# First-layer contraction cut into three pieces and spread over the tensor engine's step, with a deeper ring for plain products

A Trainium2 kernel in raw Bass, reviewed for correctness before it was run.

## The reference

~~~python
import numpy as np
import jax
import jax.numpy as jnp
def _softmax(x, axis=-1):
    return jax.nn.softmax(x, axis=axis)
def _gelu(x):
    return jax.nn.gelu(x, approximate=True)
def _silu(x):
    return jax.nn.silu(x)
def _sigmoid(x):
    return jax.nn.sigmoid(x)
def _layernorm(x, axis=-1, eps=1e-05):
    m = jnp.mean(x, axis=axis, keepdims=True)
    v = jnp.var(x, axis=axis, keepdims=True)
    return (x - m) / jnp.sqrt(v + eps)
def _scatter_add(tgt, idx, src, axis=0):
    return tgt.at[idx].add(src)
def _segment_sum(src, seg, n):
    return jax.ops.segment_sum(src, seg, n)
kernel_name = 'mk_dlrm_tower_d1_rec_r8_556bc9'
def setup_inputs(seed: int=0):
    np.random.seed(seed)
    _w = jnp.asarray
    def _rec_inputs():
        import jax
        import jax.numpy as jnp
        _tk = jax.random.key(seed)
        dense_ctx = jax.random.normal(jax.random.fold_in(_tk, 190), (2048, 16), jnp.float32)
        ids = jnp.stack([jax.random.randint(jax.random.fold_in(_tk, 200 + f), (2048,), 0, v, jnp.int32) for f, v in enumerate([12500, 12500, 125000, 1250, 125000, 1000, 12500, 12500, 125000, 1000, 1250, 1250, 125000, 125000, 12500, 12500, 1250, 1000, 1250, 12500, 12500, 1000, 125000, 1250, 125000, 1000, 1250, 1000, 1250, 1000, 12500, 125000, 1250, 1000, 12500, 1000, 1000, 1250, 1250])], axis=1)
        tbl_0 = 0.05 * jax.random.normal(jax.random.fold_in(_tk, 500 + 0), (12500, 16), jnp.float32)
        tbl_1 = 0.05 * jax.random.normal(jax.random.fold_in(_tk, 500 + 1), (12500, 16), jnp.float32)
        tbl_2 = 0.05 * jax.random.normal(jax.random.fold_in(_tk, 500 + 2), (125000, 16), jnp.float32)
        tbl_3 = 0.05 * jax.random.normal(jax.random.fold_in(_tk, 500 + 3), (1250, 16), jnp.float32)
        tbl_4 = 0.05 * jax.random.normal(jax.random.fold_in(_tk, 500 + 4), (125000, 16), jnp.float32)
        tbl_5 = 0.05 * jax.random.normal(jax.random.fold_in(_tk, 500 + 5), (1000, 16), jnp.float32)
        tbl_6 = 0.05 * jax.random.normal(jax.random.fold_in(_tk, 500 + 6), (12500, 16), jnp.float32)
        tbl_7 = 0.05 * jax.random.normal(jax.random.fold_in(_tk, 500 + 7), (12500, 16), jnp.float32)
        tbl_8 = 0.05 * jax.random.normal(jax.random.fold_in(_tk, 500 + 8), (125000, 16), jnp.float32)
        tbl_9 = 0.05 * jax.random.normal(jax.random.fold_in(_tk, 500 + 9), (1000, 16), jnp.float32)
        tbl_10 = 0.05 * jax.random.normal(jax.random.fold_in(_tk, 500 + 10), (1250, 16), jnp.float32)
        tbl_11 = 0.05 * jax.random.normal(jax.random.fold_in(_tk, 500 + 11), (1250, 16), jnp.float32)
        tbl_12 = 0.05 * jax.random.normal(jax.random.fold_in(_tk, 500 + 12), (125000, 16), jnp.float32)
        tbl_13 = 0.05 * jax.random.normal(jax.random.fold_in(_tk, 500 + 13), (125000, 16), jnp.float32)
        tbl_14 = 0.05 * jax.random.normal(jax.random.fold_in(_tk, 500 + 14), (12500, 16), jnp.float32)
        tbl_15 = 0.05 * jax.random.normal(jax.random.fold_in(_tk, 500 + 15), (12500, 16), jnp.float32)
        tbl_16 = 0.05 * jax.random.normal(jax.random.fold_in(_tk, 500 + 16), (1250, 16), jnp.float32)
        tbl_17 = 0.05 * jax.random.normal(jax.random.fold_in(_tk, 500 + 17), (1000, 16), jnp.float32)
        tbl_18 = 0.05 * jax.random.normal(jax.random.fold_in(_tk, 500 + 18), (1250, 16), jnp.float32)
        tbl_19 = 0.05 * jax.random.normal(jax.random.fold_in(_tk, 500 + 19), (12500, 16), jnp.float32)
        tbl_20 = 0.05 * jax.random.normal(jax.random.fold_in(_tk, 500 + 20), (12500, 16), jnp.float32)
        tbl_21 = 0.05 * jax.random.normal(jax.random.fold_in(_tk, 500 + 21), (1000, 16), jnp.float32)
        tbl_22 = 0.05 * jax.random.normal(jax.random.fold_in(_tk, 500 + 22), (125000, 16), jnp.float32)
        tbl_23 = 0.05 * jax.random.normal(jax.random.fold_in(_tk, 500 + 23), (1250, 16), jnp.float32)
        tbl_24 = 0.05 * jax.random.normal(jax.random.fold_in(_tk, 500 + 24), (125000, 16), jnp.float32)
        tbl_25 = 0.05 * jax.random.normal(jax.random.fold_in(_tk, 500 + 25), (1000, 16), jnp.float32)
        tbl_26 = 0.05 * jax.random.normal(jax.random.fold_in(_tk, 500 + 26), (1250, 16), jnp.float32)
        tbl_27 = 0.05 * jax.random.normal(jax.random.fold_in(_tk, 500 + 27), (1000, 16), jnp.float32)
        tbl_28 = 0.05 * jax.random.normal(jax.random.fold_in(_tk, 500 + 28), (1250, 16), jnp.float32)
        tbl_29 = 0.05 * jax.random.normal(jax.random.fold_in(_tk, 500 + 29), (1000, 16), jnp.float32)
        tbl_30 = 0.05 * jax.random.normal(jax.random.fold_in(_tk, 500 + 30), (12500, 16), jnp.float32)
        tbl_31 = 0.05 * jax.random.normal(jax.random.fold_in(_tk, 500 + 31), (125000, 16), jnp.float32)
        tbl_32 = 0.05 * jax.random.normal(jax.random.fold_in(_tk, 500 + 32), (1250, 16), jnp.float32)
        tbl_33 = 0.05 * jax.random.normal(jax.random.fold_in(_tk, 500 + 33), (1000, 16), jnp.float32)
        tbl_34 = 0.05 * jax.random.normal(jax.random.fold_in(_tk, 500 + 34), (12500, 16), jnp.float32)
        tbl_35 = 0.05 * jax.random.normal(jax.random.fold_in(_tk, 500 + 35), (1000, 16), jnp.float32)
        tbl_36 = 0.05 * jax.random.normal(jax.random.fold_in(_tk, 500 + 36), (1000, 16), jnp.float32)
        tbl_37 = 0.05 * jax.random.normal(jax.random.fold_in(_tk, 500 + 37), (1250, 16), jnp.float32)
        tbl_38 = 0.05 * jax.random.normal(jax.random.fold_in(_tk, 500 + 38), (1250, 16), jnp.float32)
        _rk = jax.random.fold_in(_tk, 7)
        W_top1 = 0.0606339 * jax.random.normal(jax.random.fold_in(_tk, 801), (272, 512), jnp.float32)
        W_top2 = 0.0441942 * jax.random.normal(jax.random.fold_in(_tk, 802), (512, 256), jnp.float32)
        W_top3 = 0.0625 * jax.random.normal(jax.random.fold_in(_tk, 803), (256, 1), jnp.float32)
        b_top1 = jnp.zeros((512,), jnp.float32)
        b_top2 = jnp.zeros((256,), jnp.float32)
        return (dense_ctx, ids, tbl_0, tbl_1, tbl_2, tbl_3, tbl_4, tbl_5, tbl_6, tbl_7, tbl_8, tbl_9, tbl_10, tbl_11, tbl_12, tbl_13, tbl_14, tbl_15, tbl_16, tbl_17, tbl_18, tbl_19, tbl_20, tbl_21, tbl_22, tbl_23, tbl_24, tbl_25, tbl_26, tbl_27, tbl_28, tbl_29, tbl_30, tbl_31, tbl_32, tbl_33, tbl_34, tbl_35, tbl_36, tbl_37, tbl_38, W_top1, b_top1, W_top2, b_top2, W_top3)
    dense_ctx, ids, tbl_0, tbl_1, tbl_2, tbl_3, tbl_4, tbl_5, tbl_6, tbl_7, tbl_8, tbl_9, tbl_10, tbl_11, tbl_12, tbl_13, tbl_14, tbl_15, tbl_16, tbl_17, tbl_18, tbl_19, tbl_20, tbl_21, tbl_22, tbl_23, tbl_24, tbl_25, tbl_26, tbl_27, tbl_28, tbl_29, tbl_30, tbl_31, tbl_32, tbl_33, tbl_34, tbl_35, tbl_36, tbl_37, tbl_38, W_top1, b_top1, W_top2, b_top2, W_top3 = _rec_inputs()
    def _L0_rec_setup():
        import jax, jax.numpy as jnp
        import numpy as np
        B, F0, D = (256, 39, 16)
        LAYER_SIZES = [128, 128, 128]
        key = jax.random.key(seed)
        ks = jax.random.split(key, 1 + 2 * len(LAYER_SIZES))
        inputs = jax.random.normal(ks[0], (B, F0, D), dtype=jnp.float32)
        out = {'inputs': inputs}
        field_nums = [F0]
        for i, size in enumerate(LAYER_SIZES):
            fk = field_nums[-1]
            fan_in = F0 * fk
            scale = np.sqrt(2.0 / (fan_in + size)).astype(np.float32)
            out[f'w{i}'] = jax.random.normal(ks[1 + 2 * i], (F0, fk, size), dtype=jnp.float32) * scale
            out[f'b{i}'] = jnp.zeros((size,), dtype=jnp.float32)
            field_nums.append(size // 2)
        return out
    _L0_rec_all = _L0_rec_setup()
    _L0_rec_in = {k: v for k, v in _L0_rec_all.items() if k in ('w0', 'w1', 'w2', 'b0', 'b1', 'b2')}
    del _L0_rec_all
    return {'dense_ctx': dense_ctx, 'ids': ids, 'tbl_0': tbl_0, 'tbl_1': tbl_1, 'tbl_2': tbl_2, 'tbl_3': tbl_3, 'tbl_4': tbl_4, 'tbl_5': tbl_5, 'tbl_6': tbl_6, 'tbl_7': tbl_7, 'tbl_8': tbl_8, 'tbl_9': tbl_9, 'tbl_10': tbl_10, 'tbl_11': tbl_11, 'tbl_12': tbl_12, 'tbl_13': tbl_13, 'tbl_14': tbl_14, 'tbl_15': tbl_15, 'tbl_16': tbl_16, 'tbl_17': tbl_17, 'tbl_18': tbl_18, 'tbl_19': tbl_19, 'tbl_20': tbl_20, 'tbl_21': tbl_21, 'tbl_22': tbl_22, 'tbl_23': tbl_23, 'tbl_24': tbl_24, 'tbl_25': tbl_25, 'tbl_26': tbl_26, 'tbl_27': tbl_27, 'tbl_28': tbl_28, 'tbl_29': tbl_29, 'tbl_30': tbl_30, 'tbl_31': tbl_31, 'tbl_32': tbl_32, 'tbl_33': tbl_33, 'tbl_34': tbl_34, 'tbl_35': tbl_35, 'tbl_36': tbl_36, 'tbl_37': tbl_37, 'tbl_38': tbl_38, 'W_top1': W_top1, 'b_top1': b_top1, 'W_top2': W_top2, 'b_top2': b_top2, 'W_top3': W_top3, 'L0_rec_w0': _L0_rec_in['w0'], 'L0_rec_w1': _L0_rec_in['w1'], 'L0_rec_w2': _L0_rec_in['w2'], 'L0_rec_b0': _L0_rec_in['b0'], 'L0_rec_b1': _L0_rec_in['b1'], 'L0_rec_b2': _L0_rec_in['b2']}
def reference(dense_ctx, ids, tbl_0, tbl_1, tbl_2, tbl_3, tbl_4, tbl_5, tbl_6, tbl_7, tbl_8, tbl_9, tbl_10, tbl_11, tbl_12, tbl_13, tbl_14, tbl_15, tbl_16, tbl_17, tbl_18, tbl_19, tbl_20, tbl_21, tbl_22, tbl_23, tbl_24, tbl_25, tbl_26, tbl_27, tbl_28, tbl_29, tbl_30, tbl_31, tbl_32, tbl_33, tbl_34, tbl_35, tbl_36, tbl_37, tbl_38, W_top1, b_top1, W_top2, b_top2, W_top3, L0_rec_w0, L0_rec_w1, L0_rec_w2, L0_rec_b0, L0_rec_b1, L0_rec_b2):
    import jax
    import jax.numpy as jnp
    def _L0_rec_ref(inputs, w0, w1, w2, b0, b1, b2):
        import jax, jax.numpy as jnp
        import numpy as np
        B, F0, D = (256, 39, 16)
        LAYER_SIZES = [128, 128, 128]
        x0 = inputs
        xk = inputs
        params = [(w0, b0), (w1, b1), (w2, b2)]
        n_layers = len(params)
        direct = []
        for idx, (W, b) in enumerate(params):
            z = jnp.einsum('bhd,bkd,hks->bsd', x0, xk, W) + b[None, :, None]
            z = jax.nn.relu(z)
            if idx != n_layers - 1:
                half = z.shape[1] // 2
                xk = z[:, :half, :]
                direct.append(z[:, half:, :])
            else:
                direct.append(z)
        logit = jnp.sum(jnp.concatenate(direct, axis=1), axis=-1)
        return logit
    e = jnp.stack([tbl_0[ids[:, 0]], tbl_1[ids[:, 1]], tbl_2[ids[:, 2]], tbl_3[ids[:, 3]], tbl_4[ids[:, 4]], tbl_5[ids[:, 5]], tbl_6[ids[:, 6]], tbl_7[ids[:, 7]], tbl_8[ids[:, 8]], tbl_9[ids[:, 9]], tbl_10[ids[:, 10]], tbl_11[ids[:, 11]], tbl_12[ids[:, 12]], tbl_13[ids[:, 13]], tbl_14[ids[:, 14]], tbl_15[ids[:, 15]], tbl_16[ids[:, 16]], tbl_17[ids[:, 17]], tbl_18[ids[:, 18]], tbl_19[ids[:, 19]], tbl_20[ids[:, 20]], tbl_21[ids[:, 21]], tbl_22[ids[:, 22]], tbl_23[ids[:, 23]], tbl_24[ids[:, 24]], tbl_25[ids[:, 25]], tbl_26[ids[:, 26]], tbl_27[ids[:, 27]], tbl_28[ids[:, 28]], tbl_29[ids[:, 29]], tbl_30[ids[:, 30]], tbl_31[ids[:, 31]], tbl_32[ids[:, 32]], tbl_33[ids[:, 33]], tbl_34[ids[:, 34]], tbl_35[ids[:, 35]], tbl_36[ids[:, 36]], tbl_37[ids[:, 37]], tbl_38[ids[:, 38]]], axis=1)
    z = _L0_rec_ref(e, L0_rec_w0, L0_rec_w1, L0_rec_w2, L0_rec_b0, L0_rec_b1, L0_rec_b2)
    z = z.reshape(z.shape[0], -1)
    h = jnp.concatenate([z, dense_ctx], axis=1)
    h = jnp.maximum(h @ W_top1 + b_top1, 0.0)
    h = jnp.maximum(h @ W_top2 + b_top2, 0.0)
    y = h @ W_top3
    return y
_drawn_inputs = setup_inputs
def setup_inputs(seed=0):
    import zlib
    import numpy as np
    out = dict(_drawn_inputs(seed))
    spreads = {'b_top1': (0.0, 2.0),
     'b_top2': (0.0, 2.0),
     'L0_rec_b0': (0.0, 0.348),
     'L0_rec_b1': (0.0, 0.53),
     'L0_rec_b2': (0.0, 0.8)}
    factors = {'tbl_0': 8.0,
     'tbl_1': 8.0,
     'tbl_2': 8.0,
     'tbl_3': 8.0,
     'tbl_4': 8.0,
     'tbl_5': 8.0,
     'tbl_6': 8.0,
     'tbl_7': 8.0,
     'tbl_8': 8.0,
     'tbl_9': 8.0,
     'tbl_10': 8.0,
     'tbl_11': 8.0,
     'tbl_12': 8.0,
     'tbl_13': 8.0,
     'tbl_14': 8.0,
     'tbl_15': 8.0,
     'tbl_16': 8.0,
     'tbl_17': 8.0,
     'tbl_18': 8.0,
     'tbl_19': 8.0,
     'tbl_20': 8.0,
     'tbl_21': 8.0,
     'tbl_22': 8.0,
     'tbl_23': 8.0,
     'tbl_24': 8.0,
     'tbl_25': 8.0,
     'tbl_26': 8.0,
     'tbl_27': 8.0,
     'tbl_28': 8.0,
     'tbl_29': 8.0,
     'tbl_30': 8.0,
     'tbl_31': 8.0,
     'tbl_32': 8.0,
     'tbl_33': 8.0,
     'tbl_34': 8.0,
     'tbl_35': 8.0,
     'tbl_36': 8.0,
     'tbl_37': 8.0,
     'tbl_38': 8.0,
     'L0_rec_w0': 8.0,
     'L0_rec_w1': 6.198,
     'L0_rec_w2': 4.842,
     'dense_ctx': 8.0}
    for name, (base, spread) in spreads.items():
        noise = np.random.default_rng([zlib.crc32(name.encode()), seed]).standard_normal(out[name].shape)
        drawn = base * np.exp(spread * noise) if base else spread * noise
        out[name] = jnp.asarray(drawn.astype(out[name].dtype))
    for name, factor in factors.items():
        out[name] = (out[name] * factor).astype(out[name].dtype)
    return out
~~~

## The kernel before

This version passed the check below.

~~~python
from contextlib import ExitStack
import concourse.bass as bass
from concourse import mybir
def cin_tower(nc: bass.Bass, ids, tables, dense, w_cin0, w_cin1, w_cin2, b_cin, w_top1, b_top1, w_top2, b_top2,
              w_top3, y_out):
    fp32 = mybir.dt.float32
    fp32r = mybir.dt.float32r
    int32 = mybir.dt.int32
    ALU = mybir.AluOpType
    ACT = mybir.ActivationFunctionType
    P = 128
    BATCH, FIELDS = ids.shape
    DIM = tables[0].shape[1]
    NDENSE = dense.shape[1]
    BLOCKS = BATCH // P
    TILES = 4
    TD = DIM // TILES
    COLS = TD * P
    HALF = 64
    C0 = w_cin0.shape[2]
    U0 = 3
    R0 = U0 * FIELDS
    C1 = w_cin1.shape[1]
    WRAP = U0 * (C0 - 1) + U0 - 1 + FIELDS
    H1 = w_top1.shape[1]
    H2 = w_top2.shape[1]
    S, L = True, False
    UNITS0 = [(L, 0, 4, 0), (L, 4, 3, 0)]
    UNITS1 = [(S, 0, 2, 0), (S, 2, 2, 0), (L, 16, 2, 0), (S, 4, 2, 0), (L, 18, 1, 1), (S, 6, 2, 0), (L, 14, 2, 0),
              (S, 8, 2, 0), (S, 10, 2, 0), (L, 12, 2, 0)]
    UNITS2A = [(S, 0, 2, 0), (L, 14, 2, 0), (S, 2, 2, 0), (L, 16, 2, 0), (S, 4, 2, 0), (L, 18, 1, 1)]
    UNITS2B = [(S, 6, 2, 0), (L, 10, 2, 0), (S, 8, 2, 0), (L, 12, 2, 0)]
    LATE = slice(6, 14)
    UNITS = [UNITS0, UNITS1, UNITS2A + UNITS2B]
    CHUNKS = [C0, C1, C1]
    SPLIT_CHUNKS = [sum(n for split, _, n, _ in u if split) for u in UNITS]
    ROWS = [R0, P, P]
    ORDER = ((2, UNITS2A), (1, UNITS1), (2, UNITS2B))
    P_RING, S_RING = 2, 2
    SPLIT_N, PLAIN_N = 2, 2
    def count(split, *pieces):
        return sum(unit[0] == split for n in pieces for unit in ORDER[n][1])
    assert count(S, 0, 1, 2) * TILES % S_RING == 0 and count(L, 0, 1, 2) * TILES % P_RING == 0
    x_dram = nc.dram_tensor("x_transposed", [BLOCKS, WRAP, DIM * P], fp32)
    s_dram = nc.dram_tensor("direct_sums", [BLOCKS, P, 2, P], fp32)
    ctx = ExitStack()
    with ctx:
        def sb(name, shape, dt=fp32):
            return ctx.enter_context(nc.sbuf_tensor(name, shape, dt))
        def ps(name):
            return ctx.enter_context(nc.psum_tensor(name, [P, 512], fp32))
        def sem(name):
            return ctx.enter_context(nc.semaphore(name))
        w = [sb(f"w{n}", [P, CHUNKS[n] - SPLIT_CHUNKS[n], P]) for n in range(3)]
        w_hi = [None] + [sb(f"w{n}_hi", [P, SPLIT_CHUNKS[n], P], fp32r) for n in (1, 2)]
        w_lo = [None] + [sb(f"w{n}_lo", [P, SPLIT_CHUNKS[n], P], fp32r) for n in (1, 2)]
        bias = sb("bias", [P, 3])
        ident = sb("ident", [P, P])
        ids_sb = sb("ids_sb", [P, BLOCKS, FIELDS], int32)
        idx = sb("idx", [P, FIELDS], int32)
        emb = sb("emb", [P, FIELDS, DIM])
        xT = sb("xT", [2 * FIELDS, DIM * P // 2])
        x3 = sb("x3", [P, COLS])
        xroll = sb("xroll", [P, C0, COLS])
        xbc = sb("xbc", [P, 2, C1, COLS])
        prod0 = sb("prod0", [P, C0, COLS])
        prod = sb("prod", [P, P_RING, PLAIN_N, COLS])
        sprod = sb("sprod", [P, S_RING, SPLIT_N, COLS])
        p_hi = sb("p_hi", [P, S_RING, SPLIT_N, COLS], fp32r)
        p_lo = sb("p_lo", [P, S_RING, SPLIT_N, COLS], fp32r)
        d01 = sb("d01", [P, TILES, COLS])
        d2 = sb("d2", [P, TILES, COLS])
        s_blk = sb("s_blk", [P, 2, P])
        staged, at = [None], 0
        for n in (1, 2):
            staged.append(xbc[:, 1, :, :].rearrange("p c n -> p (c n)")[:, at * P:(at + SPLIT_CHUNKS[n]) * P]
                          .rearrange("p (c s) -> p c s", s=P))
            at += SPLIT_CHUNKS[n]
        w0_swapped = xbc[:, 1, :, :].rearrange("p c n -> p (c n)")[:, at * P:(at + C0) * P]\
            .rearrange("p (c s) -> p c s", s=P)
        wt1 = xbc[:, 0, 0:2, :]
        wt1d = xbc[0:NDENSE, 0, 2, :]
        wt2 = xbc[:, 0, 3:5, :].rearrange("p a (b n) -> p (a b) n", n=H2)
        wt3 = xbc[:, 0, 5, 0:2]
        bt1 = xbc[:, 0, 5, 2:6]
        bt2 = xbc[:, 0, 5, 6:8]
        dn = xbc[:, 0, 5, 8:8 + BLOCKS * NDENSE].rearrange("p (i n) -> p i n", n=NDENSE)
        dnT = xbc[0:NDENSE, 0, 6:10, :].rearrange("p a n -> p (a n)")
        s01 = xbc[:, 0, 10:14, :].rearrange("p a n -> p (a n)")
        s2 = xbc[:, 0, 14:18, :].rearrange("p a n -> p (a n)")
        h1 = d2
        h2 = prod[:, 0, :, :]
        y_sb = d01[0:1, :, :].rearrange("p a n -> p (a n)")
        z = [ps("z0"), ps("z1"), ps("z2")]
        tp = [ps("tp0"), ps("tp1")]
        xk1, xk2 = ps("xk1"), [ps("xk2_0"), ps("xk2_1")]
        ph = [xk1, *xk2]
        ids_in = sem("ids_in")
        w_in = sem("w_in")
        ident_ok = sem("ident_ok")
        w0_ready = sem("w0_ready")
        w_hi_ready = sem("w_hi_ready")
        w_lo_ready = sem("w_lo_ready")
        idx_ready = sem("idx_ready")
        gathered = sem("gathered")
        transposed = sem("transposed")
        xT_ready = sem("xT_ready")
        xT_saved = sem("xT_saved")
        l0_in = sem("l0_in")
        early_in = [sem("early_in0"), sem("early_in1")]
        late_in = [sem("late_in0"), sem("late_in1")]
        l0_ready = sem("l0_ready")
        l0_used = sem("l0_used")
        plain_ready = sem("plain_ready")
        plain_used = sem("plain_used")
        sprod_ready = sem("sprod_ready")
        hi_ready = sem("hi_ready")
        lo_ready = sem("lo_ready")
        split_used = sem("split_used")
        s_saved = sem("s_saved")
        z_read = [sem("z0_read"), sem("z1_read"), sem("z2_read")]
        xk_ready = [sem("xk1_ready"), sem("xk2_ready")]
        folds = sem("folds")
        ident_zero = sem("ident_zero")
        mlp_in = sem("mlp_in")
        s_in = sem("s_in")
        dnT_ps = sem("dnT_ps")
        dnT_ready = sem("dnT_ready")
        h1_ps = sem("h1_ps")
        h1_ready = sem("h1_ready")
        h2_ps = sem("h2_ps")
        h2_ready = sem("h2_ready")
        y_ps = sem("y_ps")
        y_ready = sem("y_ready")
        y_out_done = sem("y_out_done")
        block = ctx.enter_context(nc.Block())
        L0_LOADS = 2 * U0
        EARLY_LOADS, LATE_LOADS = 4, 2
        XT_BANKS = 2
        XT_SAVES = 2
        W_LOADS = 7
        N0 = len(UNITS0)
        LAST = BLOCKS * TILES - 1
        def done(split, g, *pieces):
            return count(split, 1) + g * count(split, 0, 1, 2) + count(split, *pieces)
        class Unit:
            def __init__(self, layer, spec, number, buf):
                self.layer, self.number, self.buf = layer, number, buf
                self.split, self.chunk, self.full, self.half = spec
                self.late = LATE.start <= self.chunk < LATE.stop
        def units_of(g, t, piece, last=False):
            nth = {S: count(S, *range(piece)), L: count(L, *range(piece))}
            if last and t == TILES - 1 and piece == 2:
                nth = {S: count(S, 0), L: count(L, 0)}
            out = []
            for spec in ORDER[piece][1]:
                split = spec[0]
                buf = (count(split, 1) + t * count(split, 0, 1, 2) + nth[split]) % (S_RING if split else P_RING)
                out.append(Unit(ORDER[piece][0], spec, done(split, g) + nth[split], buf))
                nth[split] += 1
            return out
        def first_units():
            nth, out = {S: 0, L: 0}, []
            for spec in UNITS1:
                split = spec[0]
                out.append(Unit(1, spec, nth[split], nth[split] % (S_RING if split else P_RING)))
                nth[split] += 1
            return out
        ADDS = 10
        def folds_at(i, k):
            return ADDS * (i + 1) + k + 1
        @block.sync
        def _(sp):
            def load_l0(i, t):
                for u in range(U0):
                    rows = slice(u * FIELDS, (u + 1) * FIELDS)
                    src = x_dram[i, 0:FIELDS, t * COLS:(t + 1) * COLS]
                    sp.dma_start(x3[rows, :], src).then_inc(l0_in, 16)
                    first = x_dram[i, u:u + FIELDS, t * COLS:(t + 1) * COLS]
                    row = DIM * P
                    rolled = bass.AP(first.tensor, first.offset, [[row, FIELDS], [U0 * row, C0], [1, COLS]])
                    sp.dma_start(xroll[rows, :, :], rolled).then_inc(l0_in, 16)
            def load_xbc(i, t, chunks, loaded):
                for a in range(2):
                    c, n = chunks.start, min(chunks.stop, C1 - a) - chunks.start
                    first = x_dram[i, 2 * c + a:2 * c + a + 1, t * COLS:(t + 1) * COLS]
                    src = bass.AP(first.tensor, first.offset, [[0, HALF], [2 * DIM * P, n], [1, COLS]])
                    sp.dma_start(xbc[a * HALF:(a + 1) * HALF, t % 2, c:c + n, :], src).then_inc(loaded[t % 2], 16)
            def load_early(i, t):
                load_xbc(i, t, slice(0, LATE.start), early_in)
                load_xbc(i, t, slice(LATE.stop, C1), early_in)
            def load_late(i, t):
                load_xbc(i, t, LATE, late_in)
            def save_xT(i):
                sp.wait_ge(xT_ready, (i + 1) * XT_BANKS)
                rows = x_dram[i, :, :].rearrange("f (a n) -> (f a) n", a=2)
                n = 2 * (WRAP - FIELDS)
                sp.dma_start(rows[0:2 * FIELDS, :], xT[:, :]).then_inc(xT_saved, 16)
                sp.dma_start(rows[2 * FIELDS:2 * WRAP, :], xT[0:n, :]).then_inc(xT_saved, 16)
            sp.dma_start(ids_sb[:, :, :], ids.rearrange("(i p) f -> p i f", p=P)).then_inc(ids_in, 16)
            sp.dma_start(w[0][0:R0, :, :], w_cin0[0]).then_inc(w_in, 16)
            sp.dma_start(w0_swapped[0:R0, :, :], w_cin0[1]).then_inc(w_in, 16)
            for n, src in ((1, w_cin1), (2, w_cin2)):
                sp.dma_start(staged[n][:, :, :], src[:, 0:SPLIT_CHUNKS[n], :]).then_inc(w_in, 16)
                sp.dma_start(w[n][:, :, :], src[:, SPLIT_CHUNKS[n]:CHUNKS[n], :]).then_inc(w_in, 16)
            sp.dma_start(bias[:, :], b_cin).then_inc(w_in, 16)
            save_xT(0)
            sp.wait_ge(xT_saved, XT_SAVES * 16)
            load_l0(0, 0)
            load_early(0, 0)
            load_late(0, 0)
            sp.wait_ge(l0_ready, N0)
            load_l0(0, 1)
            sp.wait_ge(w_lo_ready, 2)
            load_early(0, 1)
            load_late(0, 1)
            sp.wait_ge(l0_ready, 2 * N0)
            load_l0(0, 2)
            def step(i, t, last):
                g = i * TILES + t
                if t == 1 and not last:
                    sp.wait_ge(xT_saved, (i + 2) * XT_SAVES * 16)
                if not (last and t + 3 >= TILES):
                    sp.wait_ge(l0_ready, N0 * (g + 3))
                    load_l0(i + (t + 3) // TILES, (t + 3) % TILES)
                if t == 0 and not last:
                    save_xT(i + 1)
                if not (last and t + 2 >= TILES):
                    sp.wait_ge(plain_ready, done(L, g, 0))
                    load_early(i + (t + 2) // TILES, (t + 2) % TILES)
                    sp.wait_ge(plain_ready, done(L, g, 0, 1, 2))
                    load_late(i + (t + 2) // TILES, (t + 2) % TILES)
            with sp.Fori(0, BLOCKS - 1) as i:
                for t in range(TILES):
                    step(i, t, False)
            for t in range(TILES):
                step(BLOCKS - 1, t, True)
            sp.wait_ge(plain_ready, done(L, LAST - 1, 0, 1, 2))
            with nc.allow_non_contiguous_dma(reason="small bias and weight columns"):
                sp.dma_start(wt1, w_top1[0:2 * P, :].rearrange("(a p) n -> p a n", p=P)).then_inc(mlp_in, 16)
                sp.dma_start(wt1d, w_top1[2 * P:2 * P + NDENSE, :]).then_inc(mlp_in, 16)
                sp.dma_start(wt2, w_top2.rearrange("(a p) n -> p a n", p=P)).then_inc(mlp_in, 16)
                sp.dma_start(wt3, w_top3).then_inc(mlp_in, 16)
                sp.dma_start(bt1, b_top1).then_inc(mlp_in, 16)
                sp.dma_start(bt2, b_top2).then_inc(mlp_in, 16)
                sp.dma_start(dn, dense.rearrange("(i p) n -> p i n", p=P)).then_inc(mlp_in, 16)
            sp.wait_ge(s_saved, BLOCKS * 16)
            for n, s in enumerate((s01, s2)):
                sp.dma_start(s.rearrange("p (i n) -> p i n", n=P),
                             s_dram[:, :, n, :].rearrange("i p n -> p i n")).then_inc(s_in, 16)
            sp.wait_ge(y_ready, BATCH // COLS)
            sp.dma_start(y_out.rearrange("b o -> o b"), y_sb).then_inc(y_out_done, 16)
            sp.wait_ge(y_out_done, 16)
        MLP_LOADS = 7
        @block.gpsimd
        def _(pool):
            nc.gpsimd.memset(ident[:, :], 0.0).then_inc(ident_zero, 1)
            pool.wait_ge(ident_zero, 1)
            nc.gpsimd.affine_select(out=ident[:, :], in_=ident[:, :], compare_op=ALU.not_equal, fill=1.0, base=0,
                                    pattern=[[-1, P]], channel_multiplier=1).then_inc(ident_ok, 1)
            nc.gpsimd.memset(idx[:, :], 0).then_inc(folds, ADDS)
            pool.wait_ge(folds, ADDS)
            def stage_ids(i):
                nc.gpsimd.tensor_copy(idx[:, :], ids_sb[:, i, :]).then_inc(idx_ready, 1)
            def gather(fields):
                for f in fields:
                    nc.gpsimd.indirect_dma_start(
                        out=emb[:, f, :], out_offset=None, in_=tables[f],
                        in_offset=bass.IndirectOffsetOnAxis(ap=idx[:, f:f + 1], axis=0)).then_inc(gathered, 16)
            def add(i, k, out, a, b):
                pool.wait_ge(folds, folds_at(i, k - 1))
                nc.gpsimd.tensor_tensor(out, a, b, ALU.add).then_inc(folds, 1)
            def fold_tile(i, t):
                pool.wait_ge(z_read[2], i * TILES + t + 2)
                for n, d in enumerate((d01, d2)):
                    add(i, 2 * (t - 1) + n, d[:, t, :], d[:, t - 1, :], d[:, t, :])
            def fold_block(i):
                e = TILES - 1
                for n, d in enumerate((d01, d2)):
                    add(i, 6 + 2 * n, d[:, e, 0:COLS // 2], d[:, e, 0:COLS // 2], d[:, e, COLS // 2:COLS])
                    add(i, 7 + 2 * n, s_blk[:, n, :], d[:, e, 0:P], d[:, e, P:2 * P])
                pool.wait_ge(folds, folds_at(i, ADDS - 1))
                nc.gpsimd.dma_start(s_dram[i, :, :, :], s_blk[:, :, :]).then_inc(s_saved, 16)
            def multiply(g, wait_used):
                pool.wait_ge(l0_in, (g + 1) * L0_LOADS * 16)
                for k, (_, c, n, _) in enumerate(UNITS0):
                    if wait_used:
                        pool.wait_ge(l0_used, N0 * (g - 1) + k + 1)
                    nc.gpsimd.tensor_tensor(prod0[0:R0, c:c + n, :],
                                            x3[0:R0, :].unsqueeze(1).to_broadcast([R0, n, COLS]),
                                            xroll[0:R0, c:c + n, :], ALU.mult).then_inc(l0_ready, 1)
            def body(i, before, fetch, last):
                shares = (9, 10, 10, 10)
                assert sum(shares) == FIELDS
                for t in range(TILES):
                    if not (last and t + 2 >= TILES):
                        multiply(i * TILES + t + 2, True)
                    if t == 0:
                        if fetch:
                            pool.wait_ge(transposed, (i + 2) * XT_BANKS)
                        if before:
                            fold_tile(i - 1, TILES - 1)
                        if fetch:
                            stage_ids(i + 2)
                            pool.wait_ge(idx_ready, i + 3)
                        if before:
                            fold_block(i - 1)
                    elif t >= 2:
                        if t == 2 and before:
                            pool.wait_ge(s_saved, i * 16)
                        fold_tile(i, t - 1)
                    if fetch:
                        gather(range(sum(shares[:t]), sum(shares[:t + 1])))
            pool.wait_ge(ids_in, 16)
            stage_ids(0)
            pool.wait_ge(idx_ready, 1)
            gather(range(FIELDS))
            pool.wait_ge(transposed, XT_BANKS)
            stage_ids(1)
            pool.wait_ge(idx_ready, 2)
            gather(range(20))
            multiply(0, False)
            gather(range(20, 30))
            multiply(1, True)
            gather(range(30, FIELDS))
            body(0, False, True, False)
            with pool.Fori(1, BLOCKS - 2) as i:
                body(i, True, True, False)
            body(BLOCKS - 2, True, False, False)
            body(BLOCKS - 1, True, False, True)
            fold_tile(BLOCKS - 1, TILES - 1)
            fold_block(BLOCKS - 1)
        @block.scalar
        def _(act):
            def save_transposed(i, t):
                act.wait_ge(transposed, i * XT_BANKS + t + 1)
                nc.scalar.activation(xT[:, t * 512:(t + 1) * 512], tp[t][0:2 * FIELDS, :], ACT.Copy).then_inc(xT_ready, 1)
            def feed(layer, t, xk, rows):
                for a in range(2):
                    nc.scalar.activation(xk[a * HALF:(a + 1) * HALF, :], z[layer][0:HALF, :], ACT.Relu,
                                         bias=bias[0:HALF, layer:layer + 1]).then_inc(xk_ready[layer], 1)
                nc.scalar.activation(d01[rows, t, :], z[layer][HALF:P, :], ACT.Relu,
                                     bias=bias[HALF:P, layer:layer + 1]).then_inc(z_read[layer], 1)
            def feed0(g, t):
                act.wait_ge(l0_used, N0 * (g + 1))
                feed(0, t, xk1, slice(0, HALF))
            def feed1(t, n):
                act.wait_ge(plain_used, n + P_RING)
                feed(1, t, xk2[t % 2], slice(HALF, P))
            for layer in range(3):
                act.nop().then_inc(z_read[layer], 1)
            act.wait_ge(w_in, W_LOADS * 16)
            for n in (1, 2):
                nc.scalar.activation(w_hi[n][:, :, :], staged[n][:, :, :], ACT.Copy).then_inc(w_hi_ready, 1)
            for t in range(XT_BANKS):
                save_transposed(0, t)
            def round_high(units):
                for u in units:
                    if u.split:
                        act.wait_ge(sprod_ready, u.number + 1)
                        act.wait_ge(split_used, u.number + 1)
                        nc.scalar.activation(p_hi[:, u.buf, :, :], sprod[:, u.buf, :, :],
                                             ACT.Copy).then_inc(hi_ready, 1)
            def halves(units):
                AHEAD = 2
                at = [n for n, u in enumerate(units) if u.split][AHEAD - 1] + 1
                return units[:at], units[at:]
            def step(i, t, before, last):
                g = i * TILES + t
                final = last and t == TILES - 1
                first, rest = halves(units_of(g, t, 0))
                round_high(first)
                if before or t > 0:
                    direct2(g - 1, (t - 1) % TILES, done(L, g))
                if not final:
                    act.wait_ge(folds, folds_at(i - 1, (3, 5, 9)[t]) if t < TILES - 1 else folds_at(i, 1))
                    feed0(g + 1, (t + 1) % TILES)
                round_high(rest)
                if not final:
                    first, rest = halves(units_of(g, t, 1))
                    round_high(first)
                    if t == 0 and not last:
                        act.wait_ge(xT_saved, (i + 1) * XT_SAVES * 16)
                        for n in range(XT_BANKS):
                            save_transposed(i + 1, n)
                    round_high(rest)
                first, rest = halves(units_of(g, t, 2, last))
                round_high(first)
                if not final:
                    feed1((t + 1) % TILES, done(L, g, 0, 1))
                round_high(rest)
            def direct2(g, t, n):
                act.wait_ge(plain_used, n + P_RING)
                nc.scalar.activation(d2[:, t, :], z[2][:, :], ACT.Relu, bias=bias[:, 2:3]).then_inc(z_read[2], 1)
            feed0(0, 0)
            round_high(first_units())
            feed1(0, count(L, 1))
            for t in range(TILES):
                step(0, t, False, False)
            with act.Fori(1, BLOCKS - 1) as i:
                for t in range(TILES):
                    step(i, t, True, False)
            for t in range(TILES):
                step(BLOCKS - 1, t, True, True)
            direct2(LAST, TILES - 1, done(L, LAST, 0, 2))
            act.wait_ge(dnT_ps, 1)
            act.wait_ge(mlp_in, MLP_LOADS * 16)
            for n in range(4):
                nc.scalar.activation(dnT[:, n * COLS:(n + 1) * COLS], (tp + z)[n][0:NDENSE, :],
                                     ACT.Copy).then_inc(dnT_ready, 1)
            for n in range(BATCH // COLS):
                for m in range(H1 // P):
                    act.wait_ge(h1_ps, n * 4 + m + 1)
                    nc.scalar.activation(h1[:, m, :], (z + tp)[m][:, :], ACT.Relu,
                                         bias=bt1[:, m:m + 1]).then_inc(h1_ready, 1)
                for m in range(H2 // P):
                    act.wait_ge(h2_ps, n * 2 + m + 1)
                    nc.scalar.activation(h2[:, m, :], ph[m][:, :], ACT.Relu,
                                         bias=bt2[:, m:m + 1]).then_inc(h2_ready, 1)
                act.wait_ge(y_ps, n + 1)
                nc.scalar.activation(y_sb[:, n * COLS:(n + 1) * COLS], ph[2][0:1, :],
                                     ACT.Copy).then_inc(y_ready, 1)
        @block.vector
        def _(dve):
            dve.wait_ge(w_in, W_LOADS * 16)
            nc.vector.tensor_tensor(w[0][0:R0, :, :], w[0][0:R0, :, :], w0_swapped[0:R0, :, :],
                                    ALU.add).then_inc(w0_ready, 1)
            for n in (1, 2):
                dve.wait_ge(w_hi_ready, n)
                nc.vector.tensor_tensor(w_lo[n][:, :, :], staged[n][:, :, :], w_hi[n][:, :, :],
                                        ALU.subtract).then_inc(w_lo_ready, 1)
            def multiply(u, b):
                xk = xk1 if u.layer == 1 else xk2[b]
                ring, ready = (sprod, sprod_ready) if u.split else (prod, plain_ready)
                c, n = u.chunk, u.full
                last = nc.vector.tensor_tensor(ring[:, u.buf, 0:n, :], xk[:, :].unsqueeze(1).to_broadcast([P, n, COLS]),
                                               xbc[:, b, c:c + n, :], ALU.mult)
                if u.half:
                    last = nc.vector.tensor_tensor(ring[0:HALF, u.buf, n, :], xk[0:HALF, :], xbc[0:HALF, b, c + n, :],
                                                   ALU.mult)
                last.then_inc(ready, 1)
            def subtract_high(u):
                dve.wait_ge(hi_ready, u.number + 1)
                dve.wait_ge(split_used, u.number + 1)
                nc.vector.tensor_tensor(p_lo[:, u.buf, :, :], sprod[:, u.buf, :, :],
                                        p_hi[:, u.buf, :, :], ALU.subtract).then_inc(lo_ready, 1)
            def run(units, b, late=None):
                pending = None
                for u in units:
                    if late is not None and u.late:
                        dve.wait_ge(late_in[b], late)
                        late = None
                    if u.split:
                        dve.wait_ge(lo_ready, u.number + 1)
                    else:
                        dve.wait_ge(plain_used, u.number + 1)
                    multiply(u, b)
                    if pending is not None:
                        subtract_high(pending)
                    pending = u if u.split else None
                assert pending is None
            def run_layer1(units, g, b, loads):
                dve.wait_ge(early_in[b], loads * EARLY_LOADS * 16)
                dve.wait_ge(xk_ready[0], 2 * (g + 1))
                run(units, b, loads * LATE_LOADS * 16)
            def step(i, t, last):
                g = i * TILES + t
                dve.wait_ge(xk_ready[1], 2 * (g + 1))
                run(units_of(g, t, 0), t % 2)
                if not (last and t == TILES - 1):
                    run_layer1(units_of(g, t, 1), g + 1, (t + 1) % 2, i * (TILES // 2) + (t + 1) // 2 + 1)
                run(units_of(g, t, 2, last), t % 2)
            dve.nop().then_inc(lo_ready, S_RING)
            run_layer1(first_units(), 0, 0, 1)
            with dve.Fori(0, BLOCKS - 1) as i:
                for t in range(TILES):
                    step(i, t, False)
            for t in range(TILES):
                step(BLOCKS - 1, t, True)
        @block.tensor
        def _(pe):
            def transpose_block(i):
                pe.wait_ge(gathered, (i + 1) * FIELDS * 16)
                if not isinstance(i, int):
                    pe.wait_ge(xT_ready, i * XT_BANKS)
                for t in range(XT_BANKS):
                    for d in range(4):
                        dims = slice(t * 4 + d, FIELDS * DIM, DIM // 2)
                        last = nc.tensor.transpose(tp[t][0:2 * FIELDS, d * P:(d + 1) * P],
                                                   emb[:, :, :].rearrange("p f d -> p (f d)")[:, dims], ident[:, :])
                    last.then_inc(transposed, 1)
            def contract(units, ends=False, begins=False):
                for m, u in enumerate(units):
                    if u.split:
                        pe.wait_ge(lo_ready, u.number + 1 + S_RING)
                    else:
                        pe.wait_ge(plain_ready, u.number + 1)
                    out = z[u.layer][:, :]
                    for j in range(u.full + u.half):
                        ch = u.chunk + j
                        r = slice(0, HALF if j == u.full else P)
                        start = begins and m == 0 and j == 0
                        stop = ends and m == len(units) - 1 and j == u.full + u.half - 1
                        if u.split:
                            hi, lo = p_hi[r, u.buf, j, :], p_lo[r, u.buf, j, :]
                            nc.tensor.matmul(out, w_hi[u.layer][r, ch, :], hi, start=start, stop=False)
                            nc.tensor.matmul(out, w_hi[u.layer][r, ch, :], lo, start=False, stop=False)
                            last = nc.tensor.matmul(out, w_lo[u.layer][r, ch, :], hi, start=False, stop=stop)
                        else:
                            last = nc.tensor.matmul(out, w[u.layer][r, ch - SPLIT_CHUNKS[u.layer], :],
                                                    prod[r, u.buf, j, :], start=start, stop=stop)
                    last.then_inc(split_used if u.split else plain_used, 1)
            def contract0(g):
                for k, (_, c, n, _) in enumerate(UNITS0):
                    pe.wait_ge(l0_ready, N0 * g + k + 1)
                    for ch in range(c, c + n):
                        last = nc.tensor.matmul(z[0][:, :], w[0][0:R0, ch, :], prod0[0:R0, ch, :], start=(ch == 0),
                                                stop=(ch == C0 - 1))
                    last.then_inc(l0_used, 1)
            def step(i, t, last):
                g = i * TILES + t
                more = not (last and t == TILES - 1)
                if more:
                    pe.wait_ge(z_read[0], g + 2)
                    contract0(g + 1)
                else:
                    transpose_dense()
                pe.wait_ge(z_read[2], g + 1)
                contract(units_of(g, t, 0), begins=True)
                if t == 0 and not last:
                    transpose_block(i + 1)
                if more:
                    pe.wait_ge(z_read[1], g + 2)
                    contract(units_of(g, t, 1), begins=True, ends=True)
                contract(units_of(g, t, 2, last), ends=True)
            def transpose_dense():
                pe.wait_ge(mlp_in, MLP_LOADS * 16)
                pe.wait_ge(z_read[0], LAST + 2)
                pe.wait_ge(z_read[1], LAST + 2)
                for i in range(BLOCKS):
                    last = nc.tensor.transpose((tp + z)[i // 4][0:NDENSE, (i % 4) * P:(i % 4 + 1) * P], dn[:, i, :],
                                               ident[:, :])
                last.then_inc(dnT_ps, 1)
            pe.nop().then_inc(plain_used, P_RING)
            pe.nop().then_inc(split_used, S_RING)
            pe.wait_ge(ident_ok, 1)
            transpose_block(0)
            pe.wait_ge(w0_ready, 1)
            contract0(0)
            pe.wait_ge(w_lo_ready, 2)
            contract(first_units(), begins=True, ends=True)
            with pe.Fori(0, BLOCKS - 1) as i:
                for t in range(TILES):
                    step(i, t, False)
            for t in range(TILES):
                step(BLOCKS - 1, t, True)
            pe.wait_ge(dnT_ready, 4)
            pe.wait_ge(z_read[2], BLOCKS * TILES + 1)
            pe.wait_ge(s_in, 32)
            for n in range(BATCH // COLS):
                cols = slice(n * COLS, (n + 1) * COLS)
                for m in range(H1 // P):
                    if n > 0:
                        pe.wait_ge(h1_ready, (n - 1) * 4 + m + 1)
                    rows = slice(m * P, (m + 1) * P)
                    nc.tensor.matmul((z + tp)[m][:, :], wt1[:, 0, rows], s01[:, cols], start=True, stop=False)
                    nc.tensor.matmul((z + tp)[m][:, :], wt1[:, 1, rows], s2[:, cols], start=False, stop=False)
                    nc.tensor.matmul((z + tp)[m][:, :], wt1d[:, rows], dnT[:, cols], start=False,
                                     stop=True).then_inc(h1_ps, 1)
                for m in range(H2 // P):
                    pe.wait_ge(h1_ready, (n + 1) * 4)
                    if n > 0:
                        pe.wait_ge(h2_ready, (n - 1) * 2 + m + 1)
                    for k in range(H1 // P):
                        last = nc.tensor.matmul(ph[m][:, :], wt2[:, k, m * P:(m + 1) * P], h1[:, k, :],
                                                start=(k == 0), stop=(k == H1 // P - 1))
                    last.then_inc(h2_ps, 1)
                pe.wait_ge(h2_ready, (n + 1) * 2)
                if n > 0:
                    pe.wait_ge(y_ready, n)
                for k in range(H2 // P):
                    last = nc.tensor.matmul(ph[2][0:1, :], wt3[:, k:k + 1], h2[:, k, :],
                                            start=(k == 0), stop=(k == H2 // P - 1))
                last.then_inc(y_ps, 1)
def kernel(**inputs):
    import numpy as np
    import concourse.bacc as bacc
    from concourse import mybir as mb
    from concourse.bass_utils import run_bass_kernel_spmd
    f32 = np.float32
    w0, w1, w2 = (np.asarray(inputs[f"L0_rec_w{n}"]) for n in range(3))
    fields, _, size = w0.shape
    u0 = 3
    c0 = (fields // 2 + 1 + u0 - 1) // u0
    w_cin0 = np.zeros((2, u0 * fields, c0, size), f32)
    for c in range(c0):
        for u in range(u0):
            r = u0 * c + u
            if r <= fields // 2:
                i = np.arange(fields)
                j = (i + r) % fields
                w_cin0[0, u * fields:(u + 1) * fields, c] = w0[i, j]
                if r > 0:
                    w_cin0[1, u * fields:(u + 1) * fields, c] = w0[j, i]
    def pairs(w):
        h, k, s = w.shape
        full = np.concatenate([w, w[h - h % 2:]])
        return np.ascontiguousarray(full.reshape(-1, 2, k, s).transpose(1, 2, 0, 3).reshape(2 * k, -1, s))
    a = {
        "ids": np.asarray(inputs["ids"]),
        "dense": np.asarray(inputs["dense_ctx"]),
        "w_cin0": w_cin0, "w_cin1": pairs(w1), "w_cin2": pairs(w2),
        "b_cin": np.stack([np.asarray(inputs[f"L0_rec_b{n}"]) for n in range(3)], axis=1),
        "w_top1": np.asarray(inputs["W_top1"]),
        "b_top1": np.asarray(inputs["b_top1"]).reshape(-1, 128).T,
        "w_top2": np.asarray(inputs["W_top2"]),
        "b_top2": np.asarray(inputs["b_top2"]).reshape(-1, 128).T,
        "w_top3": np.asarray(inputs["W_top3"]).reshape(-1, 128).T,
    }
    for f in range(fields):
        a[f"tbl_{f}"] = np.asarray(inputs[f"tbl_{f}"])
    a = {name: np.ascontiguousarray(v) for name, v in a.items()}
    nc = bacc.Bacc("TRN2", target_bir_lowering=False, num_devices=1)
    ap = {name: nc.dram_tensor(name, v.shape, mb.dt.from_np(v.dtype), kind="ExternalInput").ap()
          for name, v in a.items()}
    batch = a["ids"].shape[0]
    y = nc.dram_tensor("y", (batch, 1), mb.dt.float32, kind="ExternalOutput").ap()
    cin_tower(nc, ap["ids"], [ap[f"tbl_{f}"] for f in range(fields)], ap["dense"], ap["w_cin0"], ap["w_cin1"],
              ap["w_cin2"], ap["b_cin"], ap["w_top1"], ap["b_top1"], ap["w_top2"], ap["b_top2"], ap["w_top3"], y)
    r = run_bass_kernel_spmd(nc, [a], core_ids=[0])
    return r.results[0]["y"]
~~~

## The change

The layer-0 contraction used to run as one block at the head of each tile's step, where the tensor engine could wait for its products. The change cuts it into three units. Two run one tile earlier, inside and just after the layer-1 contraction, and the third stays at the head of the next step. The ring of unsplit products grows from two slots to three, so that the vector engine can run further ahead while the tensor engine does the interleaved layer-0 work.

~~~diff
--- before.py
+++ after.py
@@ -24,9 +24,9 @@
     WRAP = U0 * (C0 - 1) + U0 - 1 + FIELDS
     H1 = w_top1.shape[1]
     H2 = w_top2.shape[1]
     S, L = True, False
-    UNITS0 = [(L, 0, 4, 0), (L, 4, 3, 0)]
+    UNITS0 = [(L, 0, 2, 0), (L, 2, 3, 0), (L, 5, 2, 0)]
     UNITS1 = [(S, 0, 2, 0), (S, 2, 2, 0), (L, 16, 2, 0), (S, 4, 2, 0), (L, 18, 1, 1), (S, 6, 2, 0), (L, 14, 2, 0),
               (S, 8, 2, 0), (S, 10, 2, 0), (L, 12, 2, 0)]
     UNITS2A = [(S, 0, 2, 0), (L, 14, 2, 0), (S, 2, 2, 0), (L, 16, 2, 0), (S, 4, 2, 0), (L, 18, 1, 1)]
     UNITS2B = [(S, 6, 2, 0), (L, 10, 2, 0), (S, 8, 2, 0), (L, 12, 2, 0)]
@@ -34,10 +34,11 @@
     UNITS = [UNITS0, UNITS1, UNITS2A + UNITS2B]
     CHUNKS = [C0, C1, C1]
     SPLIT_CHUNKS = [sum(n for split, _, n, _ in u if split) for u in UNITS]
     ROWS = [R0, P, P]
+    BEFORE0 = 5
     ORDER = ((2, UNITS2A), (1, UNITS1), (2, UNITS2B))
-    P_RING, S_RING = 2, 2
+    P_RING, S_RING = 3, 2
     SPLIT_N, PLAIN_N = 2, 2
     def count(split, *pieces):
         return sum(unit[0] == split for n in pieces for unit in ORDER[n][1])
     assert count(S, 0, 1, 2) * TILES % S_RING == 0 and count(L, 0, 1, 2) * TILES % P_RING == 0
@@ -509,31 +510,38 @@
                         else:
                             last = nc.tensor.matmul(out, w[u.layer][r, ch - SPLIT_CHUNKS[u.layer], :],
                                                     prod[r, u.buf, j, :], start=start, stop=stop)
                     last.then_inc(split_used if u.split else plain_used, 1)
-            def contract0(g):
-                for k, (_, c, n, _) in enumerate(UNITS0):
-                    pe.wait_ge(l0_ready, N0 * g + k + 1)
-                    for ch in range(c, c + n):
-                        last = nc.tensor.matmul(z[0][:, :], w[0][0:R0, ch, :], prod0[0:R0, ch, :], start=(ch == 0),
-                                                stop=(ch == C0 - 1))
-                    last.then_inc(l0_used, 1)
+            def contract0(g, k):
+                _, c, n, _ = UNITS0[k]
+                pe.wait_ge(l0_ready, N0 * g + k + 1)
+                for ch in range(c, c + n):
+                    last = nc.tensor.matmul(z[0][:, :], w[0][0:R0, ch, :], prod0[0:R0, ch, :], start=(ch == 0),
+                                            stop=(ch == C0 - 1))
+                last.then_inc(l0_used, 1)
             def step(i, t, last):
                 g = i * TILES + t
                 more = not (last and t == TILES - 1)
                 if more:
-                    pe.wait_ge(z_read[0], g + 2)
-                    contract0(g + 1)
+                    contract0(g + 1, 2)
                 else:
                     transpose_dense()
                 pe.wait_ge(z_read[2], g + 1)
                 contract(units_of(g, t, 0), begins=True)
                 if t == 0 and not last:
                     transpose_block(i + 1)
                 if more:
                     pe.wait_ge(z_read[1], g + 2)
-                    contract(units_of(g, t, 1), begins=True, ends=True)
+                    layer1(units_of(g, t, 1), None if last and t + 2 >= TILES else g + 2)
                 contract(units_of(g, t, 2, last), ends=True)
+            def layer1(units, g):
+                contract(units[:BEFORE0], begins=True)
+                if g is not None:
+                    pe.wait_ge(z_read[0], g + 1)
+                    contract0(g, 0)
+                contract(units[BEFORE0:], ends=True)
+                if g is not None:
+                    contract0(g, 1)
             def transpose_dense():
                 pe.wait_ge(mlp_in, MLP_LOADS * 16)
                 pe.wait_ge(z_read[0], LAST + 2)
                 pe.wait_ge(z_read[1], LAST + 2)
@@ -545,11 +553,12 @@
             pe.nop().then_inc(split_used, S_RING)
             pe.wait_ge(ident_ok, 1)
             transpose_block(0)
             pe.wait_ge(w0_ready, 1)
-            contract0(0)
+            for k in range(N0):
+                contract0(0, k)
             pe.wait_ge(w_lo_ready, 2)
-            contract(first_units(), begins=True, ends=True)
+            layer1(first_units(), 1)
             with pe.Fori(0, BLOCKS - 1) as i:
                 for t in range(TILES):
                     step(i, t, False)
             for t in range(TILES):
~~~

## The check

The check is the build for the chip, then a run in the instruction-level simulator with its race detector on. The run must end, and the outputs must be finite and agree with the reference within bounds. The ways it can end:

A. it passes
B. a data race: two accesses to the same memory (SBUF, PSUM or DRAM) that nothing orders, a PSUM bank conflict among them
C. a semaphore race: a wait that different increments can meet, or an increment or clear that is not ordered with a wait and can change what the wait sees
D. deadlock or hang: instructions wait on each other for ever, whether the build finds the cycle, the simulator stops, or the run times out
E. NaN or inf turns up in an output or on the way
F. wrong values: finite, but they differ from the reference by more than the check allows
G. a read of memory that was never written or still holds another tile's data, or an access out of bounds
H. the build refuses the kernel: no space, an operand or instruction that the hardware rules do not allow, or a check of the builder such as low-precision accumulation
I. the chip stops the program with an error

## The review, before the run

**SBUF space.** This has the least slack. With `P_RING = 3`, `prod` takes 3·2·512·4 = 12,288 bytes per partition, up from 8,192. The sizes in bytes are:
- `w`: 12,800; `w_hi` and `w_lo`: 22,528.
- `xbc`: 81,920; `xroll` and `prod0`: 28,672.
- `sprod`, `p_hi`, `p_lo`: 24,576; `d01`, `d2`: 16,384.
- `xT`, `x3`, `s_blk`: 7,168; the small tensors: 5,672.

The total is 212,008. The Trainium skill's SBUF page leaves 224 − 16 = 208 KiB, or 212,992 bytes. Less than one kilobyte remains, enough for padding `bias` and `idx`. It fits narrowly.

**Plain ring.** There are 3 + 4 + 2 = 9 plain units per tile, so the assertion sees 36 % 3 = 0. Because 9 % 3 = 0, `buf` equals `number % 3` in `first_units`, in every loop trip and in the shortened last piece. `pe.nop().then_inc(plain_used, P_RING)` seeds 3. The vector wait `plain_used >= number + 1` therefore means units up to `number - 3` are consumed, and unit `number - 3` is the slot's last owner. The waits in `feed1` and `direct2` add `P_RING` symbolically. Their last plain unit still closes its group, since UNITS1 and UNITS2B both end with an L unit.

**Layer-0 counts.** `N0` is now 3, with chunks 0–1, 2–4 and 5–6. The tensor engine issues (0; 0,1,2), then (1; 0,1) in `layer1(first_units(), 1)`. Step g issues (g+1; 2), then (g+2; 0,1). `l0_used` thus rises in (tile, unit) order, and Pool's `N0 * (g - 1) + k + 1` names exactly the unit whose `prod0` chunks it overwrites. SP's `N0 * (g + 3)` still covers every read of `x3` and `xroll` by `multiply(g+2)`.

**Bank z[0].** `feed0(g+1)` waits for `l0_used >= 3(g+2)`, which is unit 2 at the head of step g. `contract0(g+2, 0)` follows `pe.wait_ge(z_read[0], g + 1)` with argument g+2, so the value is g+3: one seed plus `feed0(0..g+1)`. Units 1 and 2 need no new wait. The group stays open across layer-1 and layer-2 matmuls, transposes and the loop edge, but all of those write other banks. The Trainium skill's PSUM page limits a clear to one bank, so no partial sum is lost. Only `ch == 0` starts and only `ch == 6` stops.

**Layer-1 slicing.** `units[:BEFORE0]` carries `begins` and the remaining five carry `ends`. Each flag is set once.

**Deadlock.** In step g the tensor engine now waits for `multiply(g+2, 0)` and `multiply(g+2, 1)`, the first work of Pool's step g.
- Pool's step g−1 needs `direct2(g-2)` for its folds, which the scalar engine does in its step g−1.
- It may also need a transpose from the tensor engine's step g−1 or earlier.
- `load_l0(g+2)` comes from SP step g−1, after `multiply(g+1)` and the vector engine's step g−2. If that step has t = 1, it also follows the `xT_saved` wait, whose transpose is a step earlier still.
- Pool's unit 2 of tile g+2 waits for `contract0(g+1, 2)`, at the head of the tensor engine's step g, before the new wait.

No edge returns to the second half of step g. At start-up, `multiply(1)` needs only `contract0(0, *)` and the load after `l0_ready >= 3`.

**Last block.** At t = 1, g+2 is 63, the final tile. At t = 2 the argument is `None`, and `contract0(63, 2)` ran at the step's head. At t = 3 `transpose_dense` waits for `z_read[0] >= 65`, one seed plus 64 feeds.

**Other reuse.** `xk1`, `xk2`, `d01`, `d2` and `xbc` keep their old ordering; none relied on a two-slot ring. `h2 = prod[:, 0]` is written only after `h2_ps`, behind all tensor reads of `prod`. Summation order and dtypes are unchanged.

Least trusted place: the SBUF total, then the open z[0] group across the loop edge.

A 90%, B 2%, C 1%, D 2%, E 0.5%, F 1%, G 0.5%, H 2.5%, I 0.5%.

Forecast: A.

## The result

The version passed the check.

## Why

The change moves two of the three layer-0 units (5 of 7 chunks) into the preceding step on the tensor engine. Four things must hold: the z[0] bank is free when the early pieces start, the counts name the right trip, no new wait closes a cycle, and the larger ring fits.

**z[0] reuse.** In step g the call `layer1(units_of(g, t, 1), ... g + 2)` runs `pe.wait_ge(z_read[0], g + 1)` with argument g+2, so the value is g+3. The scalar engine's nop supplies 1 and `feed0(0)` to `feed0(g+1)` supply g+2 more, so the wait needs the read of tile g+1. That read itself waits for `N0 * (g + 2)` on `l0_used`, which unit 2 of tile g+1 completes at the head of step g. The first start-up call passes 1 and waits for 2, the nop plus `feed0(0)`. In step g a value one lower would name only the read of tile g (not run).

**Open accumulation group.** Tile g+2's sum stays open from `contract0(g, 0)` to `contract0(g + 1, 2)` at the head of step g+1. Each PSUM tensor is `[P, 512]` in fp32, one full bank, so the layer-1 and layer-2 groups in between write other banks. No transpose falls in that span, since `transpose_block` is issued before `layer1` in its step. Only chunk 0 starts the group.

**prod0 reuse.** The tensor engine retires layer-0 units in (tile, unit) order. Pool's `N0 * (g - 1) + k + 1` therefore still names the contraction of the same chunks one tile earlier. Issuing the units in another order would have broken that count (not run).

**No cycle.** In tensor-engine code, step g's head comes before `layer1`. The new waits in `layer1` need `multiply(g+2)` units 0 and 1, which open Pool's step g, and `feed0(g+1)`. The latter also waits on `folds`:
- At t=0 it needs `fold_tile(i-1, 2)`, at t=1 `fold_tile(i-1, 3)`, and at t=3 `fold_tile(i, 1)`; all three are in Pool's step g−1.
- At t=2 it needs `fold_block(i-1)`, in Pool's step g−2.

Apart from their DMA transfers, those Pool steps need at most `direct2(g-2)`, a transpose issued before `layer1` of step g−1, and layer-0 unit 2 from the head of step g−1. None needs the second half of step g. In the first block the `ADDS` seed of 10 satisfies `folds_at(-1, 9)`.

**End of the work.** The guard `None if last and t + 2 >= TILES else g + 2` stops after tile 63. Without it the tensor engine would wait for products that Pool never makes (not run).

**Plain ring.** There are 9 plain units per tile and 36 per block, both divisible by 3. The slot is `number % 3` everywhere, and the `P_RING` seed makes the vector engine's wait name that slot's last owner. Fixed offsets of 2 in `feed1` or `direct2` would have let a bank be read one plain unit early; both use `P_RING`.

**Space.** The tensors sum to 212,008 bytes per partition. Against about 212,800 usable bytes, that leaves about 800. A ring of four slots would also pass the divisibility assertion but would need 216,104 (not run).

The passing run settles that the build accepts the layout and that the run ends in agreement with the reference. No run with a wait or guard removed is shown, so the failures named above rest on counting. Whether the reordering saves time is not settled.

## On a chip

The pass does not show whether the tensor engine really waits less on a chip, since no timing is shown. It also leaves open a real overlap between a tensor-engine write and a scalar-engine read of one bank, which the Trainium skill's page "PSUM — Partial Sum Buffer" says raises an error rather than stalling; by the code, `z_read[0]` and `l0_used` keep the two apart on z[0].

## The review in hindsight

The forecast was right. What decided it was turning the call argument into a number: "argument g+2, so the value is g+3: one seed plus `feed0(0..g+1)`", together with the check that `l0_used` still rises in (tile, unit) order.

The byte count was worth the effort. It showed that the third ring slot fits by less than one kilobyte, and the build accepted it.

The z[0] paragraph names transposes among the work that the open group spans. None is issued in that span, and the conclusion does not rest on it.

One link went unstated in the deadlock part. It listed what `multiply(g+2)` needs, but the moved `z_read[0]` wait also depends on `feed0(g+1)`, and that sits behind `act.wait_ge(folds, ...)` with a different target for each t. The review spoke of Pool's step g−1 and its folds without stating that link or working out the four targets. They fall in Pool's step g−1 or g−2, which wait for nothing in the second half of step g, so the conclusion stands. The dependence on `feed0(g+1)` is also not new: the layer-1 products contracted ahead of the wait already need `xk1` from it.

## What to carry to other kernels

When a contraction is moved into an earlier step, turn every semaphore argument into a number for that step. Follow the moved wait back through the engine that satisfies it, including that engine's own waits.
An accumulation group may stay open across other matmuls only if none of them starts a group in the same bank and quadrants.
When a ring grows, check that the units per loop trip divide by the new size, that every seed and offset follows it, and that the bytes per partition still fit.
